# A change to a kernel

A Trainium2 kernel in raw Bass. Each change is traced through the code before it is run; then its result is given, and at the end why.

## The inputs

The reference program's inputs, by name, type and shape:

~~~text
L0_attn_x: float32 [4, 1024, 256]
L0_attn_Wq: float32 [256, 256]
L0_attn_bq: float32 [256]
L0_attn_Wk: float32 [256, 256]
L0_attn_bk: float32 [256]
L0_attn_Wv: float32 [256, 256]
L0_attn_bv: float32 [256]
L0_attn_Wo: float32 [256, 256]
L0_attn_bo: float32 [256]
L0_ffn_w_gate: float32 [8, 256]
L0_ffn_W1: float32 [8, 256, 1024]
L0_ffn_b1: float32 [8, 1024]
L0_ffn_W2: float32 [8, 1024, 256]
L0_ffn_b2: float32 [8, 256]
L1_attn_h_filter: float32 [4, 256]
L1_attn_g_filter: float32 [4, 256]
L1_attn_h_synth: float32 [4, 256]
L1_attn_g_synth: float32 [4, 256]
L1_attn_norm_gamma: float32 [256]
L1_attn_norm_beta: float32 [256]
L1_ffn_gate_w: float32 [8, 256]
L1_ffn_w1: float32 [8, 256, 256]
L1_ffn_b1: float32 [8, 256]
L1_ffn_w2: float32 [8, 256, 256]
L1_ffn_b2: float32 [8, 256]
~~~

## The kernel

This version passes the check below. Parts that the changes do not touch are left out, as marked.

~~~python
from contextlib import ExitStack
import concourse.bass as bass
from concourse import mybir
FP32 = mybir.dt.float32
BF16 = mybir.dt.bfloat16
I32 = mybir.dt.int32
ALU = mybir.AluOpType
ACT = mybir.ActivationFunctionType
AX = mybir.AxisListType
P = 128
B, S, D = 4, 1024, 256
N = B * S
H, HD = 16, 16
KC = D // P
NT = N // P
TB = S // P
E = 8
NH = B * H
L1, L2 = S // 2, S // 4
HALF = 512
# ... lines 21 to 23 left out
RING = 3
MAXROWS = 2
SLOTS = 4
class Mem:
    uses = {}
    def __init__(self, nc, stack):
        self.nc, self.stack, self.sems = nc, stack, []
    def clear(self):
        for sem in self.sems:
            self.nc.gpsimd.sem_clear(sem)
    @staticmethod
    def label(name):
        n = Mem.uses[name] = Mem.uses.get(name, -1) + 1
        return f"{name}_{n}" if n else name
    def sb(self, name, shape, dt=FP32):
        return self.stack.enter_context(self.nc.sbuf_tensor(self.label(name), shape, dt))
    def ps(self, name, shape=(P, HALF), dt=FP32):
        return self.stack.enter_context(self.nc.psum_tensor(self.label(name), list(shape), dt))
    def sem(self, name):
        self.sems.append(self.stack.enter_context(self.nc.semaphore(self.label(name))))
        return self.sems[-1]
def wait_from(eng, sem, value):
    if not isinstance(value, int) or value > 0:
        eng.wait_ge(sem, value)
def wait_apart(eng, spare, sem, value):
    if not isinstance(value, int) or value > 0:
        eng.wait_ge(sem, value)
        eng.sem_inc(spare, 1)
# ... lines 52 to 64 left out
    c.ident = mem.sb("ident", [P, P])
# ... lines 66 to 83 left out
def stage_project(nc, a, c):
    CH = HALF
    with ExitStack() as stack:
        mem = Mem(nc, stack)
        w = mem.sb("w_qkv", [P, KC, 3 * D])
        bias = mem.sb("b_qk", [P, 2, KC])
        bv = mem.sb("bv_all", [P, D])
        xt = [mem.sb(f"xt{u}", [P, KC, CH]) for u in range(2)]
# ... lines 92 to 102 left out
        spare_p = mem.sem("a_spare")
        stored = [mem.sem(f"a_stored{u}") for u in range(4)]
        with nc.Block() as block:
            @block.sync
            def _(sp):
                sp.dma_start(w[:, :, :], a.wqkv.rearrange("(c p) n -> p c n", p=P)).then_inc(loaded_w, 16)
                sp.dma_start(bias[:, :, :], a.bqk).then_inc(loaded_w, 16)
                sp.dma_start(bv[:, :], a.bv.partition_broadcast(P)).then_inc(loaded_w, 16)
# ... lines 111 to 141 left out
            def _(act):
                def evacuate(b):
                    for u in range(2):
# ... lines 145 to 149 left out
                        for m in range(4):
# ... lines 151 to 153 left out
                            nc.scalar.activation(full[m % 2][:, :], pq[m][:, :], ACT.Identity,
                                                 bias=bias[:, m // 2, m % 2:m % 2 + 1]).then_inc(full_ready, 1)
                            wait_from(act, stored[m], b * 32 + 16 * u)
                            nc.scalar.activation(part[m][:, 0, :], pq[m][:, :], ACT.Identity,
                                                 bias=bias[:, m // 2, m % 2:m % 2 + 1]).then_inc(part1_ready, 1)
                peeled(act, B, evacuate)
            @block.gpsimd
            def _(pool):
                def second(b):
                    for u in range(2):
                        for m in range(4):
                            wait_apart(pool, spare_p, rest_ready, b * 8 + 4 * u + m + 1)
                            nc.gpsimd.tensor_copy(part[m][:, 1, :], rest[m % 2][:, :]).then_inc(part2_ready, 1)
                peeled(pool, B, second)
            @block.vector
            def _(dve):
# ... lines 170 to 178 left out
                def split(b):
                    for u in range(2):
# ... lines 181 to 186 left out
                        for t in range(4):
                            dve.wait_ge(v_ready, b * 8 + 4 * u + t + 1)
                            nc.vector.tensor_tensor(
                                c.v[:, bass.ds(b * H, H), u * 4 + t, :],
                                pv[t][:, 0:D].rearrange("p (h r) -> p h r", h=H),
                                bv[:, :].rearrange("p (h r) -> p h r", h=H), ALU.add).then_inc(v_done, 1)
# ... lines 193 to 199 stand in the diff
        qs = mem.sb("q_stack", [STACK + MAXROWS, SLOTS, S], BF16)
        ks = mem.sb("k_stack", [STACK + MAXROWS, SLOTS, S], BF16)
# ... lines 202 to 215 left out
        spare_p = mem.sem("b_spare")
# ... lines 217 to 219 left out
        best_done = mem.sem("b_best_done")
        neg_order, parts_done = mem.sem("b_neg_order"), mem.sem("b_parts")
# ... lines 222 to 228 stand in the diff
                if not (last and u >= 2):
                    yield kt, "max0"
                if kt == ROWS_AT and not (last and u == SLOTS - 1):
                    yield kt, "rows"
# ... lines 233 to 238 left out
        def first_units():
            for at in range(PROLOGUE):
# ... lines 241 to 247 stand in the diff
                return PROLOGUE + inside
            return g * PER_GROUP + (PROLOGUE - 1 + inside)
        def bank(g, first, last, u, j):
            base = PROLOGUE if first else PROLOGUE - 1
            return ring[(base + sum(len(list(units(first, last, w))) for w in range(u)) + j) % RING]
        def groups(eng, body):
            peeled_ends(eng, GROUPS, body)
        with nc.Block() as block:
            @block.sync
            def _(sp):
                def load(g, u):
                    for dst, src, deep in ((qs, c.q_parts, True), (ks, c.k_parts, False)):
                        at = 0
                        for n in (3, 2, 1):
                            if deep:
                                rows = src[bass.ds(g * SLOTS + u, 1), :, 0:n, :]
                                rows = rows.rearrange("h r s t -> (h r) s t")
                            else:
                                rows = src[bass.ds(g * SLOTS + u, 1), :, 3 - n:4 - n, :]
                                rows = rows.rearrange("h r s t -> (h r) s t").to_broadcast([HD, n, S])
                            sp.dma_start(dst[at:at + n * HD, u, :], rows).then_inc(slot_loaded[u], 16)
# ... lines 269 to 271 left out
                def rows(u, at):
# ... lines 273 to 275 left out
                def body(g, first, last):
                    for u in range(SLOTS):
                        if first and u == 0:
                            rows(0, FIRST_ROWS)
                        if not (last and u > 0):
                            wait_from(sp, scores_ready, (g * SLOTS + u) * KT)
                            load(g + (1 if u > 0 else 0), (u + 3) % SLOTS)
# ... lines 283 to 290 stand in the diff
                nc.gpsimd.memset(ks[STACK:STACK + MAXROWS, :, :], 1.0).then_inc(init, 1)
                for j, v in enumerate(vpad):
# ... lines 293 to 297 left out
                def negate(n, u):
                    wait_apart(pool, spare_p, parts_done, n)
                    wait_apart(pool, spare_p, best_done, n + 1)
                    nc.gpsimd.tensor_scalar(neg[:, :], best[u % 2][:, :], -1.0, None, ALU.mult).then_inc(neg_order, 1)
                    wait_apart(pool, spare_p, neg_order, n * 2 + 1)
                    nc.gpsimd.tensor_copy(negp[u % 2][:, 0, :], neg[:, :]).then_inc(neg_order, 1)
                    wait_apart(pool, spare_p, neg_order, n * 2 + 2)
# ... lines 305 to 308 left out
                def body(g, first, last):
                    for u in range(SLOTS):
                        n = g * SLOTS + u
                        wait_apart(pool, spare_p, pv_done, (n - 1) * 4)
# ... lines 313 to 318 left out
            def _(pe):
                def claim(at):
                    wait_from(pe, ring_used, at - RING + 1)
# ... lines 322 to 472 left out
        self.eng, self.sem, self.count = eng, sem, 0
# ... lines 474 to 477 left out
def bcast(ap, shape):
    return ap.to_broadcast(shape)
def stage_output(nc, a, c, w2, w2_loaded):
    PAIRS, HB = TB // 2, TB // 2
    with ExitStack() as stack:
        mem = Mem(nc, stack)
# ... lines 484 to 486 left out
        at = [mem.sb(f"c_attn{u}", [P, 2, D]) for u in range(2)]
        ot = [mem.sb(f"c_attn_t{u}", [P, 2, KC, P]) for u in range(2)]
        p_tr = [mem.ps(f"c_ps_t{u}") for u in range(2)]
        p_y = [mem.ps(f"c_ps_y{u}") for u in range(2)]
# ... lines 491 to 494 left out
        summed, spare, spare_p = mem.sem("c_summed"), mem.sem("c_spare"), mem.sem("c_spare_pool")
        ao = c.ao.rearrange("p (b h) t r -> p b h t r", b=B)
        FC = w2.shape[1] // E
# ... lines 498 to 513 left out
            def _(pool):
                def add_bias(b):
                    for h in range(2):
                        wait_apart(pool, spare_p, loaded_x[h], b * 16 + 16)
                        nc.gpsimd.tensor_tensor(xin[h][:, :, :], xin[h][:, :, :],
                                                bcast(bo[:, :].unsqueeze(1), [P, HB, D]), ALU.add)\
                            .then_inc(bias_added, 1)
                pool.wait_ge(loaded_b, 16)
                peeled(pool, B, add_bias)
# ... lines 523 to 583 left out
def stage_load_stats(nc, c, src):
    HB, HALVES = TB // 2, B * 2
    with ExitStack() as stack:
        mem = Mem(nc, stack)
        loaded = [mem.sem(f"l_loaded{h}") for h in range(HALVES)]
        rows = src.rearrange("(i p) d -> p i d", p=P)
        with nc.Block() as block:
            @block.sync
            def _(sp):
                for h in range(HALVES):
                    sp.dma_start(c.y[:, h * HB:(h + 1) * HB, :], rows[:, h * HB:(h + 1) * HB, :])\
                        .then_inc(loaded[h], 16)
            @block.vector
            def _(dve):
                for h in range(HALVES):
                    dve.wait_ge(loaded[h], 16)
                    for i in range(h * HB, (h + 1) * HB):
                        row_stats(nc, c, i)
# ... lines 602 to 604 left out
        mem = Mem(nc, stack)
# ... lines 606 to 631 left out
            def _(act):
                act.wait_ge(var_ready, 1)
                nc.scalar.activation(root[:, :], var[:, :], ACT.Sqrt).then_inc(root_ready, 1)
# ... lines 635 to 638 left out
def stage_gate(nc, c, wgate, rows):
    PAIRS, HB = TB // 2, TB // 2
    with ExitStack() as stack:
        mem = Mem(nc, stack)
        wg = mem.sb("g_w", [P, KC, E])
        st = [mem.sb(f"g_rows{u}", [P, HB, D]) for u in range(2)]
        xt = [mem.sb(f"g_rows_t{u}", [P, 2, KC, P]) for u in range(2)]
# ... lines 646 to 655 left out
        with nc.Block() as block:
            @block.sync
            def _(sp):
                sp.dma_start(wg[:, :, :], wgate.rearrange("(c p) e -> p c e", p=P)).then_inc(loaded_w, 16)
                def store(b):
                    for h in range(2):
                        sp.wait_ge(ready, b * PAIRS + 2 * h + 2)
                        sp.dma_start(halves[bass.ds(b, 1), h, :, :, :].rearrange("b p t d -> (b p) t d"),
                                     st[h][:, :, :]).then_inc(stored[h], 16)
                peeled(sp, B, store)
                for h in range(2):
                    sp.wait_ge(stored[h], 16 * B)
# ... lines 668 to 715 left out
            def _(act):
                def copy_logits(i, s):
                    act.wait_ge(gated, i + 1)
                    wait_from(act, logits_turned, i - 1)
                    nc.scalar.activation(lt[s % 2][:, :, :].rearrange("e j n -> e (j n)"), p_lt[s % 2][0:E, 0:2 * P],
                                         ACT.Copy).then_inc(lt_copied, 1)
                def copy(b, first, last):
                    for s in range(PAIRS):
                        act.wait_ge(turned, b * PAIRS + s + 1)
                        wait_from(act, gated, b * PAIRS + s - 1)
                        nc.scalar.activation(xt[s % 2][:, :, :, :].rearrange("p j c n -> p (j c n)"),
                                             p_tr[s % 2][:, :], ACT.Copy).then_inc(copied, 1)
                        if not (first and s == 0):
                            copy_logits(b * PAIRS + s - 1, (s - 1) % 2)
# ... lines 730 to 736 stand in the diff
        DEEP = 8
        names = ("ex", "pr", "pr2", "eq", "cand", "oh1", "oh2", "mask", "incl", "pos", "prod")
# ... lines 739 to 746 left out
        iota_t = mem.sb("e_iota_t", [P, tiles])
        token = mem.sb("e_token", [P, NT])
        small = {n: mem.sb(f"e_{n}", [P, NT]) for n in ("mx", "sm", "rc", "w1", "w2", "cm", "slot")}
        sloti = mem.sb("e_sloti", [P, NT], I32)
        hi_i = mem.sb("e_hi_i", [P, NT], I32)
        hi = mem.sb("e_hi", [P, 2, NT])
        value = mem.sb("e_value", [P, 2, NT, 2])
# ... lines 754 to 761 stand in the diff
        p_r, p_n, p_m = mem.ps("e_ps_rank"), mem.ps("e_ps_totals"), mem.ps("e_ps_map")
        made, shifted, ex_done = mem.sem("e_made"), mem.sem("e_shifted"), mem.sem("e_ex")
# ... lines 764 to 767 left out
        with nc.Block() as block:
            @block.sync
            def _(sp):
                for b in range(B):
                    sp.dma_start(sums[b * S:(b + 1) * S, :], rows[b * S:(b + 1) * S, :]).then_inc(sums_copied, 16)
                sp.wait_ge(sums_copied, 16 * B)
# ... lines 774 to 788 left out
            def _(act):
                act.wait_ge(shifted, 1)
                nc.scalar.activation(t["ex"][:, :, :], t["ex"][:, :, :], ACT.Exp).then_inc(ex_done, 1)
                if late_loads is not None:
                    late_loads(act)
            @block.vector
            def _(dve):
# ... lines 796 to 798 left out
                def wide(x):
# ... lines 800 to 810 left out
                v.tensor_tensor(t["ex"][:, :, :], lg, wide(small["mx"]), ALU.subtract).then_inc(shifted, 1)
# ... lines 812 to 816 left out
                link(v.tensor_reduce(small["w1"][:, :], t["pr"][:, :, :], axis=AX.X, op=ALU.max))
# ... lines 818 to 820 left out
                link(v.tensor_reduce(small["w2"][:, :], t["pr2"][:, :, :], axis=AX.X, op=ALU.max))
# ... lines 822 to 826 left out
                for e in range(E):
                    scan = v.tensor_tensor_scan(out=t["incl"][:, :, e], data0=unit[:, :], data1=totals[:, :, e],
                                                initial=0.0, op0=ALU.mult, op1=ALU.add)
                    link(scan)
                link(v.tensor_tensor(t["pos"][:, :, :].rearrange("p i e -> p (i e)"), p_r[:, 0:G],
                                     t["incl"][:, :, :].rearrange("p i e -> p (i e)"), ALU.add))
# ... lines 833 to 845 stand in the diff
                    link(v.scalar_tensor_tensor(out=cnt["drop"][:, :], in0=cnt["start"][:, :], scalar=float(P),
                                                in1=cnt["drop"][:, :], op0=ALU.mult, op1=ALU.add))
                link(v.tensor_tensor(t["pos"][:, :, :], t["pos"][:, :, :], per_expert(cnt["drop"]), ALU.add))
                for k, onehot in enumerate((t["oh1"], t["oh2"])):
                    link(v.tensor_tensor(t["prod"][:, :, :], t["pos"][:, :, :], onehot[:, :, :], ALU.mult))
                    link(v.tensor_reduce(small["slot"][:, :], t["prod"][:, :, :], axis=AX.X, op=ALU.add))
                    link(v.tensor_copy(sloti[:, :], small["slot"][:, :]))
                    link(v.tensor_scalar(hi_i[:, :], sloti[:, :], 7, None, ALU.arith_shift_right))
# ... lines 854 to 863 stand in the diff
                def outer_products(g, first, last):
                    for u in range(DEEP):
                        i, k = g * (DEEP // 2) + u // 2, u % 2
                        wait_from(dve, mapped, g * DEEP + u - (DEEP - 1))
                        v.tensor_scalar(oh_lo[u][:, :], iota_p[:, :], lo[:, k, bass.ds(i, 1)], None, ALU.is_equal)
                        v.scalar_tensor_tensor(
                            out=oh_hi[u][:, :, :], in0=bcast(iota_t[:, :].unsqueeze(1), [P, 2, tiles]),
                            scalar=hi[:, k, bass.ds(i, 1)],
                            in1=bcast(value[:, k, bass.ds(i, 1), :].rearrange("p i a -> p (i a)").unsqueeze(2),
                                      [P, 2, tiles]),
                            op0=ALU.is_equal, op1=ALU.mult).then_inc(hi_done, 1)
# ... lines 875 to 894 left out
def stage_experts(nc, c, tiles, fixed, F, w1, w2, b1, b2, func, rows, sums):
    FC = F // P
    HW = min(F, HALF)
    STEP, AHEAD = (2, 2) if fixed is None else (2 * fixed, fixed)
    with ExitStack() as stack:
        mem = Mem(nc, stack)
        ig = [mem.sb(f"m_ig{u}", [P, 1], I32) for u in range(AHEAD)]
        isc = [mem.sb(f"m_is{u}", [P, 1], I32) for u in range(2)]
        xg = [mem.sb(f"m_x{u}", [P, D]) for u in range(AHEAD)]
        xt = [mem.sb(f"m_xt{u}", [P, KC, P]) for u in range(2)]
        hs = [mem.sb(f"m_h{u}", [P, F]) for u in range(2)]
        ht = [mem.sb(f"m_ht{u}", [P, FC, P]) for u in range(2)]
        ys = [mem.sb(f"m_y{u}", [P, D]) for u in range(2)]
        p_x, p_y = mem.ps("m_ps_x"), mem.ps("m_ps_y")
# ... lines 909 to 911 left out
        idx_g, idx_s = mem.sem("m_idx_g"), mem.sem("m_idx_s")
        gathered = [mem.sem(f"m_gathered{u}") for u in range(AHEAD)]
        added = [mem.sem(f"m_added{u}") for u in range(2)]
        x_turned, x_copied = mem.sem("m_x_turned"), mem.sem("m_x_copied")
        h_made, biased, act_done = mem.sem("m_h_made"), mem.sem("m_biased"), mem.sem("m_act_done")
        h_turned, h_copied = mem.sem("m_h_turned"), mem.sem("m_h_copied")
        y_made, y_biased, y_scaled = mem.sem("m_y_made"), mem.sem("m_y_biased"), mem.sem("m_y_scaled")
        spare_p = mem.sem("m_spare")
        halves = F // HW
        with nc.Block() as block:
# ... lines 922 to 924 left out
            def _(pool):
                def gather(t, u):
                    wait_apart(pool, spare_p, idx_g, t + 1)
                    pool.indirect_dma_start(out=xg[u][:, :], out_offset=None, in_=rows,
                                            in_offset=bass.IndirectOffsetOnAxis(ap=ig[u][:, :], axis=0))\
                        .then_inc(gathered[u], 16)
                def add(t, u):
                    wait_apart(pool, spare_p, idx_s, t + 1)
                    wait_apart(pool, spare_p, y_scaled, t + 1)
                    pool.indirect_dma_start(out=sums, out_offset=bass.IndirectOffsetOnAxis(ap=isc[u][:, :], axis=0),
                                            in_=ys[u][:, :], in_offset=None, bounds_check=N - 1, oob_is_err=False,
                                            compute_op=ALU.add).then_inc(added[u], 16)
                for u in range(AHEAD):
                    gather(u, u)
                def body(g, first, last):
                    t = g * STEP
                    for u in range(STEP):
# ... lines 942 to 946 left out
                        if fixed is None:
                            wait_apart(pool, spare_p, added[u % 2], before[u % 2])
                        elif u - 1 in (0, fixed):
                            wait_apart(pool, spare_p, added[0], before[0])
                            wait_apart(pool, spare_p, added[1], before[1])
                        add(t + u - 1, (u - 1) % 2)
                steps(pool, body)
                if fixed is None:
                    pool.wait_ge(added[0], 8 * tiles)
                add(tiles - 1, 1)
                for u in range(2):
                    pool.wait_ge(added[u], 8 * tiles)
            @block.tensor
            def _(pe):
                def turn_x(g, u):
                    t, a = g * STEP + u, u % AHEAD
                    pe.wait_ge(gathered[a], g * (STEP // AHEAD * 16) + (u // AHEAD * 16 + 16))
                    wait_from(pe, x_copied, t)
                    for k in range(KC):
                        mm = nc.tensor.transpose(p_x[:, k * P:(k + 1) * P], xg[a][:, k * P:(k + 1) * P], c.ident[:, :])
                    mm.then_inc(x_turned, 1)
                owner = [pe.alloc_register(Mem.label("owner_pe")) for u in range(2)]
# ... lines 969 to 975 left out
                def first_product(t, u, e):
                    pe.wait_ge(x_copied, t + 1)
                    for half in range(halves):
                        wait_from(pe, biased, t * halves + (half - BUFS * halves + 1))
                        for k in range(KC):
                            mm = nc.tensor.matmul(p_hs[u % BUFS][:, half * HW:(half + 1) * HW], xt[u][:, k, :],
                                                  w1[:, bass.ds(e * KC + k, 1), half * HW:(half + 1) * HW]
                                                  .rearrange("p a f -> p (a f)"),
                                                  start=(k == 0), stop=(k == KC - 1))
                        mm.then_inc(h_made, 1)
# ... lines 986 to 993 left out
                def second_product(t, u, e):
                    wait_from(pe, y_biased, t)
                    for f in range(FC):
                        if f % (HW // P) == 0:
                            pe.wait_ge(h_copied, t * halves + f // (HW // P) + 1)
                        mm = nc.tensor.matmul(p_y[:, 0:D], ht[u][:, f, :],
                                              w2[:, bass.ds(e * FC + f, 1), :].rearrange("p a d -> p (a d)"),
                                              start=(f == 0), stop=(f == FC - 1))
                    mm.then_inc(y_made, 1)
# ... lines 1003 to 1018 left out
            def _(act):
                def scale_y(t, u):
                    act.wait_ge(y_biased, t + 1)
                    nc.scalar.activation(ys[u][:, :], ys[u][:, :], ACT.Copy, scale=c.gains[:, bass.ds(t, 1)])\
                        .then_inc(y_scaled, 1)
                def copy_x(t, u):
                    act.wait_ge(x_turned, t + 1)
                    wait_from(act, h_made, (t - 1) * halves)
                    nc.scalar.activation(xt[u][:, :, :].rearrange("p c n -> p (c n)"), p_x[:, 0:D], ACT.Identity)\
                        .then_inc(x_copied, 1)
                def body(g, first, last):
                    t = g * STEP
                    for u in range(STEP):
                        for half in range(halves):
                            act.wait_ge(biased, (t + u) * halves + half + 1)
                            span = hs[u % 2][:, half * HW:(half + 1) * HW]
                            nc.scalar.activation(span, span, func).then_inc(act_done, 1)
# ... lines 1036 to 1043 left out
            def _(dve):
                owner = [dve.alloc_register(Mem.label("owner_dve")) for u in range(2)]
# ... lines 1046 to 1052 left out
                def gather_indices(t, u):
                    nc.vector.tensor_copy(ig[u][:, :], c.gather[:, bass.ds(t, 1)]).then_inc(idx_g, 1)
                def bias_h(t, u, e):
                    wait_from(dve, h_turned, (t - 1) * halves)
                    for half in range(halves):
                        dve.wait_ge(h_made, t * halves + half + 1)
# ... lines 1059 to 1062 left out
                def copy_h(t, u):
                    wait_from(dve, y_made, t - 1)
# ... lines 1065 to 1068 left out
                def bias_y(t, u, e):
                    dve.wait_ge(y_made, t + 1)
                    wait_from(dve, added[u], (t - u) * 8)
                    nc.vector.tensor_copy(isc[u][:, :], c.scatter[:, bass.ds(t, 1)]).then_inc(idx_s, 1)
                    nc.vector.tensor_tensor(ys[u][:, :], p_y[:, 0:D], b2[:, bass.ds(e, 1), :]
                                            .rearrange("p a d -> p (a d)"), ALU.add).then_inc(y_biased, 1)
                def body(g, first, last):
                    t = g * STEP
                    for u in range(STEP):
                        bias_h(t + u, u % 2, expert(g, u))
                        if not (last and u >= STEP - AHEAD):
                            gather_indices(t + u + AHEAD, u % AHEAD)
# ... lines 1081 to 1085 left out
                for u in range(AHEAD):
                    gather_indices(u, u)
# ... lines 1088 to 1093 stand in the diff
        mem = Mem(nc, stack)
        p_tr = [mem.ps(f"t_ps{u}") for u in range(4)]
        ready, turned, copied = mem.sem("t_ready"), mem.sem("t_turned"), mem.sem("t_copied")
        PAIRS = [(0, 2), (1, 3), (4, 6), (5, 7)]
        with nc.Block() as block:
            @block.vector
            def _(dve):
                nc.vector.memset(c.xe[:, :, :, L1:L1 + 2], 0.0)
                nc.vector.memset(c.xo[:, :, :, 0:1], 0.0)
                with dve.Fori(0, B) as b:
                    for t in range(TB):
                        normalised(nc, c, c.x2[:, bass.ds(b * TB + t, 1), :].rearrange("p a d -> p (a d)"),
                                   b * TB + t).then_inc(ready, 1)
# ... lines 1107 to 1119 left out
            def _(act):
                with act.Fori(0, B) as b:
                    for s, pair in enumerate(PAIRS):
                        act.wait_ge(turned, b * len(PAIRS) + s + 1)
                        dst, at = (c.xe, 0) if s % 2 == 0 else (c.xo, 1)
                        at += (pair[0] // 2) * P
                        nc.scalar.activation(
                            dst[:, :, bass.ds(b, 1), at:at + 2 * P].rearrange("p c b n -> p (c b) n"),
                            p_tr[s][:, :].rearrange("p (c n) -> p c n", c=KC), ACT.Copy).then_inc(copied, 1)
        mem.clear()
def stage_wavelet(nc, a, c):
    with ExitStack() as stack:
        mem = Mem(nc, stack)
# ... lines 1133 to 1169 left out
        def part(x, at, n, step=1):
            return lambda k: x[:, k, :, at:at + (n - 1) * step + 1:step]
        def of_batch(x, b, at, n, step=1):
            return lambda k: x[:, k, b, at:at + (n - 1) * step + 1:step]
        with nc.Block() as block:
            @block.sync
            def _(sp):
                sp.dma_start(fil[:, :, :, :], a.filters).then_inc(loaded, 16)
            @block.gpsimd
            def _(pool):
                nc.gpsimd.memset(blocks[:, :], 1.0).then_inc(made, 1)
                pool.wait_ge(made, 1)
                bl = blocks[:, :].rearrange("p (h r) -> p h r", r=HD)
                nc.gpsimd.affine_select(out=bl, in_=bl, compare_op=ALU.is_ge, fill=0.0, base=0,
                                        pattern=[[-HD, P // HD], [0, HD]], channel_multiplier=1).then_inc(made, 1)
                pool.wait_ge(made, 2)
                nc.gpsimd.affine_select(out=bl, in_=bl, compare_op=ALU.is_ge, fill=0.0, base=HD - 1,
                                        pattern=[[HD, P // HD], [0, HD]], channel_multiplier=-1).then_inc(made, 1)
            @block.vector
            def _(dve):
# ... lines 1190 to 1281 left out
                def tiles(b):
# ... lines 1283 to 1298 left out
            def _(act):
                def first_tap(dst, src, scalar, sem):
                    nc.scalar.activation(dst, src, ACT.Copy, scale=scalar).then_inc(sem, 1)
                def diagonals(n, count, scalar):
                    for k in range(KC):
                        for j in range(count):
                            last = nc.scalar.activation(diag[:, k, n + j, :], c.ident[:, :], ACT.Copy,
                                                        scale=scalar(j)(k))
# ... lines 1307 to 1429 left out
def stage_affine(nc, a, c, weight_loads):
    HB = TB // 2
    with ExitStack() as stack:
        mem = Mem(nc, stack)
# ... lines 1434 to 1438 left out
        with nc.Block() as block:
            @block.sync
            def _(sp):
                sp.dma_start(beta[:, :], a.beta.partition_broadcast(P)).then_inc(loaded_b, 16)
                sp.dma_start(gamma[:, :], a.gamma.partition_broadcast(P)).then_inc(loaded, 16)
            @block.scalar
            def _(act):
                weight_loads(act)
            @block.gpsimd
            def _(pool):
                pool.wait_ge(loaded_b, 16)
                with pool.Fori(0, B * 2) as h:
                    part = c.x2[:, bass.ds(h * HB, HB), :]
                    nc.gpsimd.tensor_tensor(part, part, bcast(beta[:, :].unsqueeze(1), [P, HB, D]), ALU.add)\
                        .then_inc(moved, 1)
            @block.vector
            def _(dve):
                def flat(x, i):
                    return x[:, bass.ds(i, 1), :].rearrange("p a d -> p (a d)")
                def scale(i):
                    nc.vector.scalar_tensor_tensor(out=flat(c.y, i), in0=flat(c.y, i), scalar=c.mean[:, bass.ds(i, 1)],
                                                   in1=gamma[:, :], op0=ALU.subtract, op1=ALU.mult).then_inc(scaled, 1)
                def add(i):
                    dve.wait_ge(scaled, i + 1)
                    nc.vector.scalar_tensor_tensor(out=flat(c.y, i), in0=flat(c.y, i), scalar=c.rstd[:, bass.ds(i, 1)],
                                                   in1=flat(c.x2, i), op0=ALU.mult, op1=ALU.add).then_inc(summed, 1)
# ... lines 1465 to 1479 left out
def stage_store(nc, c, out):
    HB, HALVES, BUFS = TB // 2, B * 2, 4
    with ExitStack() as stack:
        mem = Mem(nc, stack)
# ... lines 1484 to 1486 left out
        rows = out.rearrange("(i p) d -> p i d", p=P)
        with nc.Block() as block:
            @block.vector
            def _(dve):
                for h in range(HALVES):
                    wait_from(dve, stored[h % BUFS], 16 * (h // BUFS))
                    for t in range(HB):
                        last = normalised(nc, c, st[h % BUFS][:, t, :], h * HB + t)
                    last.then_inc(ready, 1)
            @block.sync
            def _(sp):
                for h in range(HALVES):
                    sp.wait_ge(ready, h + 1)
                    sp.dma_start(rows[:, h * HB:(h + 1) * HB, :], st[h % BUFS][:, :, :]).then_inc(stored[h % BUFS], 16)
                for u in range(BUFS):
                    sp.wait_ge(stored[u], 16 * (HALVES // BUFS))
class Names:
    pass
def build(nc, a, out):
    Mem.uses = {}
    c = Names()
    def dram(name, shape, dt=FP32):
        return nc.dram_tensor(name, shape, dt).ap()
    c.q_parts, c.k_parts = dram("q_parts", [NH, HD, PARTS, S], BF16), dram("k_parts", [NH, HD, PARTS, S], BF16)
# ... lines 1511 to 1518 stand in the diff
        stage_constants(nc, mem, c)
        c.six = mem.sb("six", [P, NT, 6])
# ... lines 1521 to 1524 left out
        c.gather = mem.sb("gather", [P, most], I32)
        c.scatter = mem.sb("scatter", [P, most], I32)
        c.gains = mem.sb("gains", [P, most])
# ... lines 1528 to 1537 stand in the diff
            c.probs = flat[:, half:2 * half].rearrange("p (t s) -> p t s", t=TB)
# ... lines 1539 to 1567 stand in the diff
            c.y = m.sb("y", [P, NT, D])
            c.x2 = m.sb("x2", [P, NT, D])
            with ExitStack() as inner2:
                m2 = Mem(nc, inner2)
                c.xe = m2.sb("x_even", [P, KC, B, L1 + 2])
                c.xo = m2.sb("x_odd", [P, KC, B, L1 + 2])
                stage_load_stats(nc, c, sums[0])
# ... lines 1575 to 1578 left out
            w1 = m.sb("w1_1", [P, E * KC, D])
            w2 = m.sb("w2_1", [P, E * KC, D])
            b1 = m.sb("b1_1", [P, E, D])
            b2 = m.sb("b2_1", [P, E, D])
            loaded = m.sem("loaded_1")
            def weight_loads(act):
                act.dma_start(w1[:, :, :], a.w1_1.rearrange("e (c p) f -> p (e c) f", p=P)).then_inc(loaded, 16)
                act.dma_start(w2[:, :, :], a.w2_1.rearrange("e (c p) f -> p (e c) f", p=P)).then_inc(loaded, 16)
                act.dma_start(b1[:, :, :], a.b1_1.partition_broadcast(P)).then_inc(loaded, 16)
                act.dma_start(b2[:, :, :], a.b2_1.partition_broadcast(P)).then_inc(loaded, 16)
# ... lines 1589 to 1594 left out
                def _(pe):
                    pe.wait_ge(loaded, 64)
                @block.vector
                def _(dve):
                    dve.wait_ge(loaded, 64)
# ... lines 1600 to 1603 left out
def kernel(**inputs):
# ... lines 1605 to 1607 left out
    g = {k: np.asarray(v) for k, v in inputs.items()}
    J = S // (2 * P)
    x = g["L0_attn_x"].reshape(B, J, P, 2, D).transpose(0, 1, 3, 2, 4).reshape(N, D)
    taps = np.stack([g["L1_attn_" + n] for n in ("h_filter", "g_filter", "h_synth", "g_synth")])
    arrays = {
        "x": x, "xt": x.T,
# ... lines 1614 to 1620 stand in the diff
        "gate_1": g["L1_ffn_gate_w"].T, "w1_1": g["L1_ffn_w1"].transpose(0, 2, 1), "b1_1": g["L1_ffn_b1"],
        "w2_1": g["L1_ffn_w2"].transpose(0, 2, 1), "b2_1": g["L1_ffn_b2"],
# ... lines 1623 to 1633 left out
    rows = r.results[0]["out_rows"]
    return rows.reshape(B, J, 2, P, D).transpose(0, 1, 3, 2, 4).reshape(B, S, D)
~~~

## The check

Each version is built for the chip and then run in the instruction-level simulator with its race detector on. The run must end, and the outputs must be finite and agree with the reference within bounds. A version can fail by a data race, a semaphore race, a deadlock, NaN or inf, wrong values, a read of memory that it has not written, or a refusal by the build. The simulator fills memory that was never written with NaN and refuses most reads of bytes that still belong to an earlier tile.

## Change 1, to the kernel above

~~~diff
--- before.py
+++ after.py
@@ -193,7 +193,7 @@
                 dve.wait_ge(loaded_w, 48)
                 peeled(dve, B, split)
         mem.clear()
-def stage_attention(nc, a, c, w1, w1_loaded):
+def stage_attention(nc, a, c):
     KT = TB
     with ExitStack() as stack:
         mem = Mem(nc, stack)
@@ -222,7 +222,6 @@
         v_copied, pv_done, o_copied = mem.sem("b_v"), mem.sem("b_pv"), mem.sem("b_o")
         rec_done = mem.sem("b_rec")
         GROUPS = NH // SLOTS
-        w1_chunks = a.w1_0.rearrange("e (c p) f -> (e c) p f", p=P)
         FOLD_AT, ROWS_AT = 4, 2
         def units(first, last, u):
             for kt in range(KT):
@@ -241,7 +240,7 @@
                 n = at - (at > FIRST_ROWS)
                 yield (at, None, 0, 0) if at == FIRST_ROWS else (at, n // (2 * KT), n % (2 * KT) // 2, n % 2)
         PER_GROUP = SLOTS * (2 * KT + 2)
-        assert PER_GROUP % RING == 0 and GROUPS == w1.shape[1]
+        assert PER_GROUP % RING == 0
         def count_before(g, first, last, u):
             inside = sum(len(list(units(first, last, w))) for w in range(u))
             if first:
@@ -283,8 +282,6 @@
                         for j, (_, kind) in enumerate(units(first, last, u)):
                             if kind == "rows":
                                 rows((u + 1) % SLOTS, count_before(g, first, last, u) + j)
-                    sp.dma_start(w1[:, bass.ds(g, 1), :], w1_chunks[bass.ds(g, 1), :, :]
-                                 .rearrange("n p f -> p n f")).then_inc(w1_loaded, 16)
                 groups(sp, body)
             @block.gpsimd
             def _(pool):
@@ -730,7 +727,7 @@
                 peeled_ends(act, B, copy)
                 copy_logits(NT // 2 - 1, (NT // 2 - 1) % 2)
         mem.clear()
-def stage_route(nc, c, tiles, fixed, rows, sums, late_loads=None):
+def stage_route(nc, c, tiles, fixed, rows, sums, late_loads=None, wide=1):
     with ExitStack() as stack:
         mem = Mem(nc, stack)
         G = NT * E
@@ -754,8 +751,9 @@
         lo = mem.sb("e_lo", [P, 2, NT])
         cnt = {n: mem.sb(f"e_{n}", [P, E]) for n in ("need", "endt", "start", "drop")}
         need_i = mem.sb("e_need_i", [P, E], I32)
-        own = mem.sb("e_own", [P, tiles, E - 1])
-        ownf = mem.sb("e_ownf", [P, tiles])
+        owners, unit_rows = tiles // wide, wide * P
+        own = mem.sb("e_own", [P, owners, E - 1])
+        ownf = mem.sb("e_ownf", [P, owners])
         oh_lo = [mem.sb(f"e_oh_lo{u}", [P, P]) for u in range(DEEP)]
         oh_hi = [mem.sb(f"e_oh_hi{u}", [P, 2, tiles]) for u in range(DEEP)]
         table = mem.sb("e_table", [P, 2, tiles])
@@ -833,13 +831,14 @@
                 link(v.tensor_tensor(t["pos"][:, :, :], t["pos"][:, :, :], totals[:, :, :], ALU.subtract))
                 count = t["incl"][:, NT - 1, :]
                 if fixed is None:
-                    link(v.tensor_scalar(need_i[:, :], count, float(P - 1), None, ALU.add))
-                    link(v.tensor_scalar(need_i[:, :], need_i[:, :], 7, None, ALU.arith_shift_right))
+                    link(v.tensor_scalar(need_i[:, :], count, float(unit_rows - 1), None, ALU.add))
+                    link(v.tensor_scalar(need_i[:, :], need_i[:, :], unit_rows.bit_length() - 1, None,
+                                         ALU.arith_shift_right))
                     link(v.tensor_copy(cnt["need"][:, :], need_i[:, :]))
                     link(v.tensor_tensor_scan(out=cnt["endt"][:, :], data0=unit[:, 0:E], data1=cnt["need"][:, :],
                                               initial=0.0, op0=ALU.mult, op1=ALU.add))
                     link(v.tensor_tensor(cnt["start"][:, :], cnt["endt"][:, :], cnt["need"][:, :], ALU.subtract))
-                    link(v.tensor_scalar(cnt["drop"][:, :], cnt["start"][:, :], float(P), None, ALU.mult))
+                    link(v.tensor_scalar(cnt["drop"][:, :], cnt["start"][:, :], float(unit_rows), None, ALU.mult))
                 else:
                     link(v.tensor_scalar(cnt["start"][:, :], iota_e[:, :], float(fixed), None, ALU.mult))
                     link(v.tensor_scalar(cnt["drop"][:, :], count, float(fixed * P), float(4 * N), ALU.is_gt, ALU.mult))
@@ -854,10 +853,10 @@
                     link(v.tensor_copy(hi[:, k, :], hi_i[:, :]))
                     link(v.scalar_tensor_tensor(out=lo[:, k, :], in0=hi[:, k, :], scalar=-float(P),
                                                 in1=small["slot"][:, :], op0=ALU.mult, op1=ALU.add))
-                link(v.tensor_tensor(own[:, :, :], bcast(iota_t[:, :].unsqueeze(2), [P, tiles, E - 1]),
-                                     bcast(cnt["start"][:, 1:E].unsqueeze(1), [P, tiles, E - 1]), ALU.is_ge))
+                link(v.tensor_tensor(own[:, :, :], bcast(iota_t[:, 0:owners].unsqueeze(2), [P, owners, E - 1]),
+                                     bcast(cnt["start"][:, 1:E].unsqueeze(1), [P, owners, E - 1]), ALU.is_ge))
                 link(v.tensor_reduce(ownf[:, :], own[:, :, :], axis=AX.X, op=ALU.add))
-                link(v.tensor_copy(c.owner[:, 0:tiles], ownf[:, :]))
+                link(v.tensor_copy(c.owner[:, 0:owners], ownf[:, :]))
                 for k, gain in enumerate((small["w1"], small["w2"])):
                     link(v.tensor_copy(value[:, k, :, 0], token[:, :]))
                     link(v.tensor_copy(value[:, k, :, 1], gain[:, :]))
@@ -1088,6 +1087,155 @@
                 load_owner(0, 0)
                 steps(dve, body)
                 bias_y(tiles - 1, 1, expert(tiles // STEP - 1, STEP - 1))
+        mem.clear()
+def stage_experts_wide(nc, c, tiles, F, w1, w2, b2, func, rows, sums):
+    FC, T = F // P, 2 * P
+    BANKS = FC // 2
+    with ExitStack() as stack:
+        mem = Mem(nc, stack)
+        ig = [[mem.sb(f"m_ig{u}{j}", [P, 1], I32) for j in range(2)] for u in range(2)]
+        isc = [[mem.sb(f"m_is{u}{j}", [P, 1], I32) for j in range(2)] for u in range(2)]
+        w1s = [mem.sb(f"m_w1{u}", [P, KC * F + FC]) for u in range(2)]
+        xg = [mem.sb(f"m_x{u}", [P, 2, D]) for u in range(2)]
+        xt = [mem.sb(f"m_xt{u}", [P, KC, T]) for u in range(2)]
+        ht = [mem.sb(f"m_ht{u}", [P, FC, T]) for u in range(2)]
+        ys = [mem.sb(f"m_y{u}", [P, 2, D]) for u in range(2)]
+        p_x = mem.ps("m_ps_x")
+        p_h = [mem.ps(f"m_ps_h{n}") for n in range(BANKS)]
+        p_y = [mem.ps(f"m_ps_y{u}") for u in range(2)]
+        idx_g, idx_s = mem.sem("m_idx_g"), mem.sem("m_idx_s")
+        w1_loaded = [mem.sem(f"m_w1_loaded{u}") for u in range(2)]
+        gathered = [mem.sem(f"m_gathered{u}") for u in range(2)]
+        added = [mem.sem(f"m_added{u}") for u in range(2)]
+        x_turned, x_copied = mem.sem("m_x_turned"), mem.sem("m_x_copied")
+        h_made, act_done = mem.sem("m_h_made"), mem.sem("m_act_done")
+        y_made, y_biased, y_scaled = mem.sem("m_y_made"), mem.sem("m_y_biased"), mem.sem("m_y_scaled")
+        spare_p, spare_sp = mem.sem("m_spare"), mem.sem("m_spare_sp")
+        assert tiles % 2 == 1
+        def sequence(eng, tile):
+            tile(0, 0, 0, False)
+            with eng.Fori(0, (tiles - 3) // 2) as g:
+                for u in (1, 0):
+                    tile(g * 2 + 2 - u, u, g + 1 - u, False)
+            tile(tiles - 2, 1, (tiles - 3) // 2, False)
+            tile(tiles - 1, 0, (tiles - 1) // 2, True)
+        with nc.Block() as block:
+            @block.sync
+            def _(sp):
+                owner = sp.alloc_register(Mem.label("owner_sp"))
+                def tile(t, u, n, last):
+                    wait_apart(sp, spare_sp, act_done, t * FC - FC)
+                    sp.reg_load(owner, c.owner[0:1, bass.ds(t, 1)])
+                    e = sp.snap(owner, min_val=0, max_val=E - 1)
+                    sp.dma_start(w1s[u][:, :], w1[bass.ds(e, 1), :, :].rearrange("e p f -> (e p) f"))\
+                        .then_inc(w1_loaded[u], 16)
+                sequence(sp, tile)
+            @block.gpsimd
+            def _(pool):
+                def gather(t, u):
+                    for j in range(2):
+                        wait_apart(pool, spare_p, idx_g, t * 2 + j + 1)
+                        pool.indirect_dma_start(out=xg[u][:, j, :], out_offset=None, in_=rows,
+                                                in_offset=bass.IndirectOffsetOnAxis(ap=ig[u][j][:, :], axis=0))\
+                            .then_inc(gathered[u], 16)
+                def add(t, u, n):
+                    wait_apart(pool, spare_p, added[1 - u], n * 32 + u * 32)
+                    for j in range(2):
+                        wait_apart(pool, spare_p, idx_s, t * 2 + j + 1)
+                        wait_apart(pool, spare_p, y_scaled, t * 2 + j + 1)
+                        pool.indirect_dma_start(out=sums, out_offset=bass.IndirectOffsetOnAxis(ap=isc[u][j][:, :], axis=0),
+                                                in_=ys[u][:, j, :], in_offset=None, bounds_check=N - 1,
+                                                oob_is_err=False, compute_op=ALU.add).then_inc(added[u], 16)
+                def tile(t, u, n, last):
+                    if not (isinstance(t, int) and t >= tiles - 2):
+                        gather(t + 2, u)
+                    add(t, u, n)
+                gather(0, 0)
+                gather(1, 1)
+                sequence(pool, tile)
+                pool.wait_ge(added[0], (tiles + 1) // 2 * 32)
+                pool.wait_ge(added[1], tiles // 2 * 32)
+            @block.tensor
+            def _(pe):
+                owner = pe.alloc_register(Mem.label("owner_pe"))
+                def turn_x(t, u, n):
+                    pe.wait_ge(gathered[u], n * 32 + 32)
+                    wait_from(pe, x_copied, t)
+                    for k in range(KC):
+                        for j in range(2):
+                            at = k * T + j * P
+                            mm = nc.tensor.transpose(p_x[:, at:at + P], xg[u][:, j, k * P:(k + 1) * P], c.ident[:, :])
+                    mm.then_inc(x_turned, 1)
+                def first_product(t, u, n):
+                    pe.wait_ge(x_copied, t + 1)
+                    pe.wait_ge(w1_loaded[u], n * 16 + 16)
+                    for f in range(FC):
+                        if f % 2 == 0:
+                            wait_from(pe, act_done, t * FC - FC + f + 2)
+                        for k in range(KC):
+                            at = k * F + f * P
+                            mm = nc.tensor.matmul(p_h[f // 2][:, f % 2 * T:(f % 2 + 1) * T], w1s[u][:, at:at + P],
+                                                  xt[u][:, k, :], start=(k == 0), stop=(k == KC - 1))
+                        if f % 2 == 1:
+                            mm.then_inc(h_made, 1)
+                def second_product(t, u, e):
+                    wait_from(pe, y_biased, t * 2 - 2)
+                    for j in range(2):
+                        for f in range(FC):
+                            if j == 0:
+                                pe.wait_ge(act_done, t * FC + f + 1)
+                            mm = nc.tensor.matmul(p_y[u][:, j * D:(j + 1) * D], ht[u][:, f, j * P:(j + 1) * P],
+                                                  w2[:, bass.ds(e * FC + f, 1), :].rearrange("p a d -> p (a d)"),
+                                                  start=(f == 0), stop=(f == FC - 1))
+                        mm.then_inc(y_made, 1)
+                def tile(t, u, n, last):
+                    first_product(t, u, n)
+                    pe.reg_load(owner, c.owner[0:1, bass.ds(t, 1)])
+                    if not last:
+                        turn_x(t + 1, 1 - u, n + u)
+                    second_product(t, u, pe.snap(owner, min_val=0, max_val=E - 1))
+                turn_x(0, 0, 0)
+                sequence(pe, tile)
+            @block.scalar
+            def _(act):
+                def tile(t, u, n, last):
+                    for f in range(FC):
+                        if f % 2 == 0:
+                            act.wait_ge(h_made, t * BANKS + f // 2 + 1)
+                        nc.scalar.activation(ht[u][:, f, :], p_h[f // 2][:, f % 2 * T:(f % 2 + 1) * T], func,
+                                             bias=w1s[u][:, KC * F + f:KC * F + f + 1]).then_inc(act_done, 1)
+                    for j in range(2):
+                        act.wait_ge(y_biased, t * 2 + j + 1)
+                        nc.scalar.activation(ys[u][:, j, :], ys[u][:, j, :], ACT.Copy,
+                                             scale=c.gains[:, bass.ds(t * 2 + j, 1)]).then_inc(y_scaled, 1)
+                sequence(act, tile)
+            @block.vector
+            def _(dve):
+                owner = dve.alloc_register(Mem.label("owner_dve"))
+                def gather_indices(t, u):
+                    for j in range(2):
+                        nc.vector.tensor_copy(ig[u][j][:, :], c.gather[:, bass.ds(t * 2 + j, 1)]).then_inc(idx_g, 1)
+                def copy_x(t, u):
+                    dve.wait_ge(x_turned, t + 1)
+                    nc.vector.tensor_copy(xt[u][:, :, :].rearrange("p c n -> p (c n)"), p_x[:, :]).then_inc(x_copied, 1)
+                def tile(t, u, n, last):
+                    if not last:
+                        copy_x(t + 1, 1 - u)
+                    if not (isinstance(t, int) and t >= tiles - 2):
+                        gather_indices(t + 2, u)
+                    dve.reg_load(owner, c.owner[0:1, bass.ds(t, 1)])
+                    e = dve.snap(owner, min_val=0, max_val=E - 1)
+                    wait_from(dve, added[u], n * 32)
+                    for j in range(2):
+                        nc.vector.tensor_copy(isc[u][j][:, :], c.scatter[:, bass.ds(t * 2 + j, 1)]).then_inc(idx_s, 1)
+                        dve.wait_ge(y_made, t * 2 + j + 1)
+                        nc.vector.tensor_tensor(ys[u][:, j, :], p_y[u][:, j * D:(j + 1) * D],
+                                                b2[:, bass.ds(e, 1), :].rearrange("p a d -> p (a d)"),
+                                                ALU.add).then_inc(y_biased, 1)
+                for u in range(2):
+                    gather_indices(u, u)
+                copy_x(0, 0)
+                sequence(dve, tile)
         mem.clear()
 def stage_to_channels(nc, c):
     with ExitStack() as stack:
@@ -1511,8 +1659,9 @@
     rows = [dram(f"rows{n}", [N, D]) for n in range(2)]
     sums = [dram(f"sums{n}", [N, D]) for n in range(2)]
     F0 = 4 * D
-    most = N * 2 // P + E - 1
-    most += most % 2
+    WIDE = 2
+    units = (N * 2 + E * (WIDE * P - 1)) // (WIDE * P)
+    most = units * WIDE
     CAP = int(1.25 * N / E) // P
     with ExitStack() as stack:
         mem = Mem(nc, stack)
@@ -1528,10 +1677,9 @@
         c.owner = mem.sb("owner", [P, most], I32)
         with ExitStack() as inner:
             m = Mem(nc, inner)
-            w1 = m.sb("w1", [P, E * KC, F0])
             w2 = m.sb("w2", [P, E * (F0 // P), D])
             late = m.sb("biases", [P, E * (F0 + D)])
-            w1_loaded, w2_loaded, b_loaded = m.sem("w1_loaded"), m.sem("w2_loaded"), m.sem("b_loaded")
+            w2_loaded, b_loaded = m.sem("w2_loaded"), m.sem("b_loaded")
             flat = w2[:, :, :].rearrange("p f d -> p (f d)")
             half = E * (F0 // P) * D // 2
             c.v = flat[:, 0:half].rearrange("p (n t r) -> p n t r", n=NH, t=TB)
@@ -1539,29 +1687,26 @@
             c.y = flat[:, half:2 * half].rearrange("p (i d) -> p i d", d=D)
             c.ao = late[:, 0:NH * TB * HD].rearrange("p (n t r) -> p n t r", n=NH, t=TB)
             stage_project(nc, a, c)
-            stage_attention(nc, a, c, w1, w1_loaded)
+            stage_attention(nc, a, c)
             FC = F0 // P
             stage_output(nc, a, c, w2, w2_loaded)
             stage_rstd(nc, c)
-            b1 = late[:, 0:E * F0].rearrange("p (e f) -> p e f", e=E)
             b2 = late[:, E * F0:E * (F0 + D)].rearrange("p (e d) -> p e d", e=E)
             stage_gate(nc, c, a.gate_0, rows[0])
             def late_loads(act):
-                act.dma_start(b1, a.b1_0.partition_broadcast(P)).then_inc(b_loaded, 16)
                 act.dma_start(b2, a.b2_0.partition_broadcast(P)).then_inc(b_loaded, 16)
                 for e in range(E // 2, E):
                     act.dma_start(w2[:, e * FC:(e + 1) * FC, :], a.w2_0[e].rearrange("(f p) d -> p f d", p=P))\
                         .then_inc(w2_loaded, 16)
-            stage_route(nc, c, most, None, rows[0], sums[0], late_loads)
+            stage_route(nc, c, most, None, rows[0], sums[0], late_loads, WIDE)
             with nc.Block() as block:
                 @block.tensor
                 def _(pe):
-                    pe.wait_ge(w1_loaded, 16 * E * KC)
                     pe.wait_ge(w2_loaded, 16 * E)
                 @block.vector
                 def _(dve):
-                    dve.wait_ge(b_loaded, 32)
-            stage_experts(nc, c, most, None, F0, w1, w2, b1, b2, ACT.Gelu, rows[0], sums[0])
+                    dve.wait_ge(b_loaded, 16)
+            stage_experts_wide(nc, c, units, F0, a.w1_0, w2, b2, ACT.Gelu, rows[0], sums[0])
             m.clear()
         with ExitStack() as inner:
             m = Mem(nc, inner)
@@ -1614,7 +1759,10 @@
         "wqkv": np.concatenate([g["L0_attn_W" + n].T for n in "qkv"], axis=1),
         "bqk": np.stack([g["L0_attn_b" + n].reshape(KC, P) for n in "qk"]).transpose(2, 0, 1),
         "bv": g["L0_attn_bv"], "wo": g["L0_attn_Wo"].T, "bo": g["L0_attn_bo"],
-        "gate_0": g["L0_ffn_w_gate"].T, "w1_0": g["L0_ffn_W1"], "b1_0": g["L0_ffn_b1"],
+        "gate_0": g["L0_ffn_w_gate"].T,
+        "w1_0": np.concatenate([
+            g["L0_ffn_W1"].reshape(E, KC, P, 4 * D).transpose(0, 2, 1, 3).reshape(E, P, KC * 4 * D),
+            g["L0_ffn_b1"].reshape(E, 4 * D // P, P).transpose(0, 2, 1)], axis=2),
         "w2_0": g["L0_ffn_W2"], "b2_0": g["L0_ffn_b2"],
         "filters": taps.reshape(4, 4, KC, P).transpose(3, 2, 0, 1),
         "gamma": g["L1_attn_norm_gamma"], "beta": g["L1_attn_norm_beta"],
~~~

### Trace

1. Hunks in order.
 - `stage_attention` loses `w1`, `w1_chunks`, the `GROUPS` half of the assert, and the SP load per group on `w1_loaded`.
 - `stage_route` gains `wide=1`. It adds `owners` and `unit_rows`, resizes `own`/`ownf`, and changes the rounding, the drop factor and the owner copy.
 - `stage_experts_wide` is new. It has five engine bodies, 7 PSUM tensors, buffers `ig, isc, w1s, xg, xt, ht, ys`, and their semaphores.
 - `build` sets `WIDE`, `units` and `most`, drops resident `w1` and `b1`, and lowers the `b_loaded` wait to 16.
 - The host packs `w1_0` with `b1`.

2. Constants. `units = (8192 + 8*255)//256 = 10232//256 = 39` and `most = 78`. `assert tiles % 2 == 1` holds for 39. `sequence` gives tile 0 (u=0, n=0). The loop has `(39-3)//2 = 18` trips: g=0 gives (1,1,0) and (2,0,1), and g=17 gives (35,1,17) and (36,0,18). Then come (37,1,18) and (38,0,19,last). Every tile appears once, with n = t//2.

3. Removed waits. The attention loads and `pe.wait_ge(w1_loaded, 16*E*KC)` go together. `late_loads` now makes one `b_loaded` increment of 16, and the wait asks for 16. `w2_loaded` keeps its 16*E wait. These match.

4. Does the parameter `wide` clash with `def wide(x)`? That function is local to `_(dve)`, while `tiles // wide` is evaluated in the outer body. The second route keeps the default 1. `unit_rows` is 256, so `bit_length()-1` is 8, giving ceil(count/256). `drop = start*256` gives row bases, and slot>>7 still indexes 128-row columns out of 78. `own` compares `iota_t[:, 0:39]` with starts in units. Owner values lie in 0..7, which fits the snaps.

5. Space and layout. Freed: `w1`, 16*1024*4 = 65536 bytes per partition. New: `w1s` 16448, `xg` 4096, `xt` 4096, `ht` 16384, `ys` 4096, about 45 KB with small tiles, replacing the old expert buffers. Route grows by a few hundred bytes. PSUM: 1 + 4 + 2 = 7 banks of 8. Host `w1_0` is [8,128,2056]: element k*1024+f*128 matches `at = k * F + f * P`, and the bias columns 2048..2055 match `KC * F + f`. The `w1s` shape agrees.

6. SP loads. Tile t waits `act_done >= 8t-8`, so every activation of tile t-2 is over, and with it the matmuls that fed them. `w1s[u]` is then free. PE waits `w1_loaded[u] >= 16n+16`: tile 1 needs 16, tile 2 needs 32, and tile 38 needs 320, the 20th load on slot 0. The load for t+2 cannot be in flight beside that of t, so the count is unambiguous.

7. Gathers. Tile t's two gathers raise `gathered[u]` by 32. `turn_x(1,1,0)` waits 32 on slot 1, `turn_x(2,0,1)` waits 64 on slot 0, and `turn_x(38,0,19)` waits 640. DVE writes the indices for t+2 only after `copy_x(t+1)`, which waits `x_turned >= t+2`. PE turned t earlier, after its gathers landed. So both `ig[u]` and `xg[u]` are free.

8. `p_x` and `xt`. Four transposes fill columns 0..511, and only the last increments `x_turned`. The Trainium skill's TensorE page says matmuls complete in program order, so the copy sees all four. The next `turn_x(t)` waits `x_copied >= t`. `xt[1-u]` was last read by `first_product(t-1)`, issued before the turn that DVE waited on. Closed.

9. `p_h`. Does ACT read a bank while PE writes its other half? PE increments `h_made` only at odd f, and ACT waits `t*4 + f//2 + 1`, so both halves are complete. In the next tile PE at even f waits `act_done >= 8t-8+f+2`, the two reads of that bank. For t=1, f=0 that is 2. The groups in one bank run one after the other, so `start` clears no open sum. This bank is handled as a whole.

10. `p_y`. The same question applies here. `p_y[u]` is one 2 KiB bank: j=0 writes columns 0..255 and j=1 writes columns 256..511. The PE code runs `for j in range(2)`, and `mm.then_inc(y_made, 1)` sits inside that loop. The only waits in it are `wait_from(pe, y_biased, t * 2 - 2)` before j=0, and `act_done` when `j == 0`. DVE waits `y_made >= t * 2 + j + 1`, then reads `p_y[u][:, j * D:(j + 1) * D]`.
 Tile 0: PE finishes j=0 and `y_made` becomes 1. DVE passes its wait for 1 and reads columns 0..255 of `p_y[0]`. Meanwhile PE issues eight matmuls for j=1 into columns 256..511 of the same bank, on the same 128 partitions, with no wait. Nothing orders the DVE read with these writes.

11. Can anything else separate them? The `y_biased` wait of tile 0 is -2 and is skipped. For tile 1 it is 0, for tile 2 it is 2, and for tile 38 it is 74, always about tile t-2. No wait in tile t names its own j=0 read. The two `p_y` buffers separate tiles, not halves. The Trainium skill's PSUM page says a TensorE write and a VectorE read of one bank and quadrant collide even at disjoint columns, and that guards must be per bank. All four quadrants are shared here. The suspicion stands.

12. Remaining places. `ys[u]` and `isc[u]` are rewritten after `added[u] >= 32n`, which covers all earlier adds of the slot. ACT scales half j after `y_biased >= 2t+j+1`, and Pool waits both `idx_s` and `y_scaled` at 2t+j+1. `add` waits `added[1-u] >= 32n+32u`: tile 1 needs 32 on slot 0 and tile 2 needs 32 on slot 1. The two adds of one tile overlap, but a 256-row unit has one expert, so its valid tokens are distinct; the fill of padded scatter entries is left out. Final waits 640 and 608 match 20 and 19 tiles.

13. Deadlock. PE tile t needs `x_copied` t+1, produced by DVE in tile t-1, and `turn_x(t+1)` needs a gather issued by Pool in tile t-1. ACT waits on `y_biased` of tile t only after all eight activations PE needs. No cycle appears.

14. Weighing. Build limits, counts and values hold. The one fault is the unguarded PSUM bank share in `p_y[u]` between `second_product` with j=1 and the DVE bias add with j=0. It recurs in all 39 tiles and has no ordering edge on any schedule. The forecast is a data race reported as a PSUM bank conflict; the doubt is whether the detector works by bank rather than by bytes.

Verdict before the run: it fails with a data race (chance of passing: 14 in 100).

### Result

The version failed with a data race.

~~~text
PsumBankConflict: PSUM bank conflict (core 0): DVE READ(m_ps_y0) and the earlier PE WRITE(m_ps_y0) both use PSUM bank 5, partitions 0-31, and nothing orders them: the earlier instruction is PE instruction #3882 and engine DVE is only synchronized with PE instructions through #3874.
Prior Instruction I-5669 :  PE Matmult out=[dt.float32@m_ps_y0_set+256:[[512, 128], [1, 256]]] in=[dt.float32@w2_set:R[PE_tmp_5659][[16384, 128], [1, 256]], dt.float32@m_ht0_set+1920:[[2048, 128], [1, 128]]] start_tensor_calc=False stop_tensor_calc=True tile_size=(128, 128) tile_position=(0, 0)  update:S[m_y_made]++1
Current Instruction I-6397 : DVE TensorTensor out=[dt.float32@m_y0_set:[[512, 128], [1, 256]]] in=[dt.float32@m_ps_y0_set:[[512, 128], [1, 256]], dt.float32@biases_set:R[DVE_tmp_6404][[10240, 128], [1, 256]]] op=AluOpType.add  update:S[m_y_biased]++1
~~~

## Trying a fix

Step 10 found it. PE's message line, `m_ps_y0` +256 with `m_ht0` +1920, is the last matmul of j=1; DVE reads offset 0, synchronized through #3874, eight short of #3882. DVE must wait for both halves, `t * 2 + 2`, keeping the single bank.

~~~diff
--- before.py
+++ after.py
@@ -1229,5 +1229,5 @@
                     for j in range(2):
                         nc.vector.tensor_copy(isc[u][j][:, :], c.scatter[:, bass.ds(t * 2 + j, 1)]).then_inc(idx_s, 1)
-                        dve.wait_ge(y_made, t * 2 + j + 1)
+                        dve.wait_ge(y_made, t * 2 + 2)
                         nc.vector.tensor_tensor(ys[u][:, j, :], p_y[u][:, j * D:(j + 1) * D],
                                                 b2[:, bass.ds(e, 1), :].rearrange("p a d -> p (a d)"),
~~~

Both bias additions now follow the last write of their tile, and `wait_from(pe, y_biased, t * 2 - 2)` keeps tile t off its bank until both reads of tile t-2 are over. PE waits for no DVE result between its halves, so no cycle arises, and `y_made` reaches 78 as awaited. No space is added. The remaining risk is a hidden fault, chiefly the two overlapping accumulating DMAs or the left-out route lines. Chance of passing: 84 in 100.

The patched version passed the check.

The run confirms that both bias additions may follow the tile's last matmul without deadlock, a second race or wrong values; the patched version was not run on a chip. The patch cures the fault: every PE write to the bank is now ordered before both DVE reads of the same tile. It gives up the overlap of the j=0 bias addition, and of the scaling and add after it, with the j=1 matmuls. The padded scatter entries rest on left-out lines.

## Why change 1 failed

The deciding rule is in the Trainium skill's PSUM page and in the message: order is owed per bank and quadrant, even at disjoint columns. Before the change, `stage_experts` raised `y_made` once per tile, after the last matmul into `p_y[:, 0:D]`, and `wait_from(pe, y_biased, t)` held the next tile's writes.

A chip would be harmed where the accesses overlap. The page gives a `PSUM_COLLISION` error and mostly wrong data for the reader; this kernel was not run there.

The trace in hindsight. The forecast was right, and steps 10 and 11 decided it. The result settles the doubt of step 14: between two engines in PSUM the checker works by bank and partitions, not by bytes.

Step 5 is false in "Route grows by a few hundred bytes". With `tiles` going from 72 to 78, `iota_t`, `oh_hi` and `table` add 24+384+48 = 456 bytes. `own` and `ownf` shrink by 924+132 = 1056. The printed route buffers shrink by 600 net.

Step 12 left the padded scatter entries open because their lines are not printed; the patched version passed with the two adds of a tile overlapping.

To carry over. When a change splits one PSUM bank into column halves with a completion increment per half, check that the engine reading the first half is ordered against TensorE's writes to the second, since the rule goes by bank and quadrant.
